# A change to a kernel

A Trainium2 kernel in raw Bass. Each change is traced through the code before it is run; then its result is given, and at the end why.

## The inputs

From the reference program:

~~~python
kernel_name = 'mk_conv_preact_d1_conv_nchw128_13a5b9'
~~~

The reference program's inputs, by name, type and shape:

~~~text
x: float32 [2, 128, 256, 256]
L0_conv_D: float32 [1, 128]
L0_conv_A_re0: float32 [128, 64]
L0_conv_A_im0: float32 [128, 64]
L0_conv_C_re0: float32 [2, 128, 64]
L0_conv_C_im0: float32 [2, 128, 64]
L0_conv_log_dt0: float32 [128]
L0_conv_A_re1: float32 [128, 64]
L0_conv_A_im1: float32 [128, 64]
L0_conv_C_re1: float32 [2, 128, 64]
L0_conv_C_im1: float32 [2, 128, 64]
L0_conv_log_dt1: float32 [128]
~~~

## The kernel

This version passes the check below. Parts that the changes do not touch are left out, as marked.

~~~python
import math
from contextlib import ExitStack
import concourse.bass as bass
from concourse import mybir
ALU = mybir.AluOpType
ACT = mybir.ActivationFunctionType
AX = mybir.AxisListType
F32 = mybir.dt.float32
F16 = mybir.dt.float16
I32 = mybir.dt.int32
P = 128
B, C, L = 2, 128, 256
N = 64
GC = 4
# ... lines 15 to 17 left out
LOW, HIGH = 32, 8
# ... lines 19 to 24 left out
MAGIC = 1.5 * 2 ** 23
TWO_PI = 2.0 * math.pi
TP1 = 6.28125
TP2 = float(round((TWO_PI - TP1) * 2 ** 22) / 2 ** 22)
TP3 = TWO_PI - TP1 - TP2
# ... lines 30 to 32 left out
CHAIN_LEAD = 5
STAT_LEAD = 7
BODY = 8
W_COLS = L + 2
def conv_block(nc, x, D, A_re, A_im, C_re, C_im, log_dt, out):
    x_v = x.rearrange("b (g c) (p s) w -> b g p c (s w)", c=GC, s=2)
    out_v = out.rearrange("b (g c) (p s) w -> b g p c (s w)", c=GC, s=2)
    v_dram = nc.dram_tensor("v_rows", [C, 4, 2 * L], F16, kind="Internal")
    y_dram = nc.dram_tensor("y_factor", [2, C // 2], F32, kind="Internal")
    ctx = ExitStack()
    with ctx:
        def sb(name, shape, dt=F32, where=ctx):
            return where.enter_context(nc.sbuf_tensor(name, shape, dt))
        def pb(name, shape, where=ctx):
            return where.enter_context(nc.psum_tensor(name, shape, F32))
        def sem(name):
            return ctx.enter_context(nc.semaphore(name))
        x_sb = sb("x_sb", [P, 4, GC, 2 * L])
        W = sb("W", [P, 2, GC * 4, W_COLS], F16)
        d_bc = sb("d_bc", [P, C])
        y_bc = sb("y_bc", [P, C])
# ... lines 54 to 106 stand in the diff
        genp.close()
        genq = ExitStack()
        p_rows = pb("p_rows", [C // 2, 2, HIGH, P], where=genq)
        genq.close()
        z_ps = pb("z_ps", [P, 2, 2, 512])
        y_ps = pb("y_ps", [P, 2, 512])
        st_ps = pb("st_ps", [P, 512])
# ... lines 114 to 130 stand in the diff
        s_mode = sem("mode_sums_in_psum")
# ... lines 132 to 137 stand in the diff
        s_ybc = sem("y_factor_broadcast")
        x_loaded = [sem(f"x_loaded{i}") for i in range(4)]
        w_loaded = [sem(f"w_loaded{i}") for i in range(2)]
        stored = [sem(f"stored{i}") for i in range(4)]
        bn_done = sem("bn_done")
        agg_done = sem("agg_done")
        mean_ps = sem("mean_ps")
        negm_done = sem("negm_done")
        dev_done = sem("dev_done")
        var_ps = sem("var_ps")
        ve_done = sem("ve_done")
        sd_done = sem("sd_done")
        rec_done = sem("rec_done")
# ... lines 151 to 156 stand in the diff
        t_done = sem("t_done")
        s1_done = sem("first_product_done")
# ... lines 159 to 163 left out
        TURNS = PAIRS // BODY
        def exists(it, j):
            return not isinstance(it, int) or 0 <= BODY * it + j < PAIRS
# ... lines 167 to 173 stand in the diff
                    step(it, j)
            for j in range(BODY):
                step(TURNS - 1, j)
        @block.sync
        def _(sp):
            with nc.allow_non_contiguous_dma(reason="two numbers per channel"):
                for a in range(2):
                    sp.dma_start(ldt[:, a:a + 1], log_dt[a].rearrange("(h o) -> h o", o=1)).then_inc(s_in, 16)
            for a in range(2):
# ... lines 183 to 190 stand in the diff
            def load_w(slot, g):
                rows = bass.AP(v_dram, g * (GC * 4 * 2 * L), [[2, P], [2 * L, GC * 4], [1, W_COLS]])
# ... lines 193 to 199 stand in the diff
                sp.dma_start(y_dram.ap().rearrange("e h -> h e"), yf[:, :]).then_inc(s_vout, 16)
            sp.wait_ge(s_vout, 32)
            load_w(0, 0)
            sp.dma_start(y_bc[:, :], y_dram.ap().rearrange("e h -> (e h)").partition_broadcast(P)
                         ).then_inc(s_ybc, 16)
# ... lines 205 to 229 left out
        def _(pool):
            pool.memset(ident[:, :], 0.0).then_inc(s_const, 1)
            pool.memset(ones_neg[:, :], -1.0 / P).then_inc(s_const, 1)
            pool.memset(ones_pos[:, :], 1.0 / P).then_inc(s_const, 1)
            pool.memset(eps_gn[:, :], GN_EPS).then_inc(s_const, 1)
            pool.wait_ge(s_const, 4)
            pool.affine_select(out=ident[:, :], in_=ident[:, :], compare_op=ALU.not_equal, fill=1.0,
                               base=0, pattern=[[-1, P]], channel_multiplier=1).then_inc(s_const, 1)
# ... lines 238 to 250 stand in the diff
                n = it * 4 + (4 * dit + v)
# ... lines 252 to 259 stand in the diff
                pool.wait_ge(nw_done, n * 4 + 1)
                pool.tensor_tensor(t[1], t[0], ve[:, k:k + 1], ALU.mult).then_inc(nw_done, 1)
                pool.wait_ge(nw_done, n * 4 + 2)
                pool.nop(nofuse=True)
                pool.tensor_scalar(t[2], t[1], -0.5, 1.5, ALU.mult, ALU.add).then_inc(nw_done, 1)
# ... lines 265 to 268 left out
                pool.nop(nofuse=True)
                pool.tensor_scalar(coef[:, v, 0:1], r, U_SCALE, None, ALU.mult).then_inc(coef_done, 1)
                pool.tensor_scalar(coef[:, v, 1:2], r, m, U_SCALE, ALU.mult, ALU.mult).then_inc(coef_done, 1)
                pool.tensor_scalar(coef[:, v, 2:2 + GC], d_unit[:, k, :], r, 1.0,
# ... lines 273 to 279 stand in the diff
                    v = jj // 2 % 4
                    pool.wait_ge(xh_done, n + 1)
                    pool.wait_ge(s1_done, least(n - 3))
                    pool.tensor_tensor(xl[:, jj % 4], u_sb[:, jj % 4], xh[:, jj % 4], ALU.subtract
                                       ).then_inc(xl_done, 1)
                    pool.wait_ge(stored[v], least(it * 16 + 16 * (jj // BODY)))
                    pool.nop(nofuse=True)
                    for c in (2 * (jj % 2), 2 * (jj % 2) + 1):
# ... lines 288 to 339 stand in the diff
                                   x_sb[:, v, c:c + 2, :].rearrange("p c (s q t) -> p (c s) t q", s=2, t=2),
                                   ACT.Identity, bias=coef[:, v, 1:2], scale=coef[:, v, 0:1]).then_inc(u_done, 1)
# ... lines 342 to 347 stand in the diff
                    act.wait_ge(s1_done, m + 2)
# ... lines 349 to 400 stand in the diff
                    if jj % 4 == 0:
                        pe.wait_ge(w_loaded[w], it * 16 + 16 * (jj // BODY) + 16)
                    pe.wait_ge(xl_done, it * BODY + j + 2)
                    for i in range(2):
                        row = 4 * (2 * (jj % 2) + i)
                        for t in range(2):
                            n_mm = 0
                            for s in range(2):
                                for u, half in ((xh, 0), (xh, 1), (xl, 0)):
                                    ins = pe.matmul(z_ps[:, jj % 2, i, L * t:L * t + L], u[:, jj % 4, 2 * i + s, t, :],
# ... lines 411 to 421 stand in the diff
                    for i in range(2):
                        row = 4 * (2 * (j % 2) + i) + 2
                        pe.wait_ge(y_free, it * (2 * BODY) + 2 * j + i + 1)
                        for s in range(2):
                            n_mm = 0
                            for t in range(2):
                                for z, half in ((zh, 0), (zh, 1), (zl, 0)):
                                    ins = pe.matmul(y_ps[:, i, L * s:L * s + L], z[:, j % 2, 2 * i + t, s, :],
# ... lines 430 to 435 stand in the diff
            count = [0]
            def chain(ins):
                count[0] += 1
                ins.then_inc(s_v, 1)
                dve.wait_ge(s_v, count[0])
            def exp_parts(src, res, power, w):
# ... lines 442 to 445 left out
                chain(dve.scalar_tensor_tensor(r, k, -LN2_HI, r, ALU.mult, ALU.add))
                chain(dve.scalar_tensor_tensor(r, k, -LN2_LO, r, ALU.mult, ALU.add))
                chain(dve.tensor_scalar(power.bitcast(I32), k, 127.0, float(2 ** 23), ALU.add, ALU.mult))
# ... lines 449 to 542 stand in the diff
                for a in range(2):
                    dst = v_view[:, :, a, c, :, :].rearrange("p e a b -> p a e b")
# ... lines 545 to 550 left out
            chain(dve.reciprocal(rl1[:, :], l1[:, :]))
            chain(dve.tensor_scalar(rl1[:, :], rl1[:, :], T_SCALE, None, ALU.mult))
            l1_v = l1[:, :].rearrange("p (e x) -> p x e", e=2)
# ... lines 554 to 579 stand in the diff
                    z_v = z_ps[:, k].rearrange("p i (a r t) -> p (i a) t r", a=2, t=2)
                    for s in range(2):
# ... lines 582 to 601 stand in the diff
        "L0_conv_C_re0", "L0_conv_C_re1", "L0_conv_C_im0", "L0_conv_C_im1",
        "L0_conv_log_dt0", "L0_conv_log_dt1"]
def kernel(**inputs):
# ... lines 605 to 609 left out
    for name in _INS:
        a = np.ascontiguousarray(inputs[name])
        arrays[f"in_{name}"] = a
        args.append(nc.dram_tensor(f"in_{name}", a.shape, mybir.dt.from_np(a.dtype), kind="ExternalInput").ap())
    out = nc.dram_tensor("out", (B, C, L, L), F32, kind="ExternalOutput").ap()
    x, d, ar0, ar1, ai0, ai1, cr0, cr1, ci0, ci1, l0, l1 = args
# ... lines 616 to 618 left out
~~~

## The check

Each version is built for the chip and then run in the instruction-level simulator with its race detector on. The run must end, and the outputs must be finite and agree with the reference within bounds. A version can fail by a data race, a semaphore race, a deadlock, NaN or inf, wrong values, a read of memory that it has not written, or a refusal by the build. The simulator fills memory that was never written with NaN and refuses most reads of bytes that still belong to an earlier tile.

## Change 1, to the kernel above

~~~diff
--- before.py
+++ after.py
@@ -54,53 +54,61 @@
         ones_neg = sb("ones_neg", [P, P])
         ones_pos = sb("ones_pos", [P, P])
         eps_gn = sb("eps_gn", [P, 1])
+        bst = sb("bst", [P, 2, GC, 6])
+        mv = sb("mv", [P, 2, 2])
+        negm = sb("negm", [P, 2])
+        dev = sb("dev", [P, 2, 2])
+        ve = sb("ve", [P, 2])
+        sd = sb("sd", [P, 2])
+        r0 = sb("r0", [P, 2])
+        nw = sb("nw", [P, 2, 4])
+        d_unit = sb("d_unit", [P, 2, GC])
+        coef = sb("coef", [P, 4, 2 + 2 * GC])
+        y_unit = sb("y_unit", [P, 4, GC])
+        turned = sb("turned", [P, 14, P])
+        ident = sb("ident", [P, P])
+        swap = sb("swap", [P, P])
+        phase = sb("phase", [P, 1])
         gen = ExitStack()
+        whole = sb("whole", [P, 2, HIGH, 2 * P], where=gen)
+        mod_hi = sb("mod_hi", [P, HIGH, 2 * P], where=gen)
+        srcs = sb("srcs", [P, 14, 2, N], where=gen)
         a_in = sb("a_in", [P, 2, 2, N], where=gen)
         c_in = sb("c_in", [P, 2, 2, 2, N], where=gen)
         ldt = sb("ldt", [P, 2], where=gen)
         dt = sb("dt", [P, 2], where=gen)
         dt_pow = sb("dt_pow", [P, 2], where=gen)
         xz = sb("xz", [P, 2 * N], where=gen)
-        th = sb("th", [P, 2 * N], where=gen)
-        tau = sb("tau", [P, 2 * N], where=gen)
+        th = sb("th", [P, 2, 2 * N], where=gen)
+        tau = sb("tau", [P, 2, 2 * N], where=gen)
+        turns = sb("turns", [P, 2, 2 * N], where=gen)
         em = sb("em", [P, 2 * N], where=gen)
+        ep = sb("ep", [P, 2 * N], where=gen)
         sin1 = sb("sin1", [P, 2 * N], where=gen)
         sinh = sb("sinh", [P, 2 * N], where=gen)
-        wk = sb("wk", [P, 8, 2 * N], where=gen)
-        srcs = sb("srcs", [P, 14, 2, N], where=gen)
-        turned = sb("turned", [P, 14, P], where=gen)
-        ident = sb("ident", [P, P], where=gen)
-        swap = sb("swap", [P, P], where=gen)
-        phase = sb("phase", [P, 1], where=gen)
+        wk = sb("wk", [P, 3, 2 * N], where=gen)
+        kw = sb("kw", [P, 12, 2 * N], where=gen)
+        kc = sb("kc", [P, 6, 2, 2 * N], where=gen)
+        mod_lo = sb("mod_lo", [P, LOW, 2 * P], where=gen)
         tab = sb("tab", [P, LOW + HIGH, 2 * P], where=gen)
-        mod = sb("mod", [P, LOW + HIGH, 2 * P], where=gen)
-        whole = sb("whole", [P, 2, HIGH, 2 * P], where=gen)
-        g_a = mod[:, 8:24, :].rearrange("p (c a) h -> p c a h", c=2)
-        g_b = mod[:, 24:40, :].rearrange("p (c a) h -> p c a h", c=2)
-        gb = sb("gb", [P, C // 2, 2, HIGH], where=gen)
-        g32 = sb("g32", [C // 2, 4, 2 * L], where=gen)
-        gabs = sb("gabs", [C // 2, 2 * L], where=gen)
-        l1 = sb("l1", [C // 2, 4], where=gen)
-        rl1 = sb("rl1", [C // 2, 4], where=gen)
-        yf = sb("yf", [C // 2, 2], where=gen)
-        v16 = sb("v16", [C // 2, 4, 2, 2 * L], F16, where=gen)
+        g_a = mod_lo[:, 0:16, :].rearrange("p (c a) h -> p c a h", c=2)
+        g_b = mod_lo[:, 16:32, :].rearrange("p (c a) h -> p c a h", c=2)
+        gb = tab[:, 20:24, :].rearrange("p t h -> p (t h)").rearrange("p (h c a) -> p h c a", c=2, a=HIGH)
+        H2 = C // 2
+        g32 = tab[0:H2, 0:8, :].rearrange("p t h -> p (t h)").rearrange("p (r m) -> p r m", r=4)
+        v16 = tab[0:H2, 8:16, :].rearrange("p t h -> p (t h)").bitcast(F16).rearrange(
+            "p (r l m) -> p r l m", r=4, l=2)
+        gabs = tab[0:H2, 16:18, :].rearrange("p t h -> p (t h)")
+        l1 = sb("l1", [H2, 4], where=gen)
+        rl1 = sb("rl1", [H2, 4], where=gen)
+        yf = sb("yf", [H2, 2], where=gen)
         gen.close()
         u_sb = sb("u_sb", [P, 4, 4, 2, P])
         xh = sb("xh", [P, 4, 4, 2, P], F16)
         xl = sb("xl", [P, 4, 4, 2, P], F16)
+        t_sb = sb("t_sb", [P, 4, GC, 2 * L])
         zh = sb("zh", [P, 2, 4, 2, P], F16)
         zl = sb("zl", [P, 2, 4, 2, P], F16)
-        t_sb = sb("t_sb", [P, 4, GC, 2 * L])
-        bst = sb("bst", [P, 2, GC, 6])
-        mv = sb("mv", [P, 2, 2])
-        negm = sb("negm", [P, 2])
-        dev = sb("dev", [P, 2])
-        ve = sb("ve", [P, 2])
-        sd = sb("sd", [P, 2])
-        r0 = sb("r0", [P, 2])
-        nw = sb("nw", [P, 2, 4])
-        d_unit = sb("d_unit", [P, 2, GC])
-        coef = sb("coef", [P, 4, 2 + 3 * GC])
         genp = ExitStack()
         p_turn = pb("p_turn", [P, 4, 512], where=genp)
         p_mode = pb("p_mode", [P, C // 2, 2 * HIGH], where=genp)
@@ -114,17 +122,24 @@
         s_in = sem("params_loaded")
         s_dbc = sem("d_broadcast")
         s_const = sem("constants_ready")
+        s_phase = sem("phase_ready")
         s_v = sem("vector_chain")
         s_tau = sem("tau_ready")
+        s_em = sem("em_ready")
+        s_k = sem("mode_factor_chain")
+        s_den = sem("denominator_ready")
+        s_rden = sem("reciprocal_ready")
         s_sin = sem("mode_sines_ready")
         s_srcs = sem("srcs_ready")
         s_turn = sem("turned_in_psum")
         s_turned = sem("turned_in_sbuf")
         s_mod = sem("moduli_ready")
+        s_turns = sem("turns_ready")
         s_whole = sem("whole_turns_ready")
         s_frac = sem("fractions_ready")
         s_sine = sem("sines_ready")
         s_tab = sem("tables_ready")
+        s_fpool = sem("pool_fractions_ready")
         s_swap = sem("exchanged_in_psum")
         s_ga = sem("g_a_ready")
         s_g = sem("g_ready")
@@ -132,6 +147,7 @@
         s_gb = sem("mode_sums_in_sbuf")
         s_rows = sem("rows_in_psum")
         s_g32 = sem("rows_in_sbuf")
+        s_hi = sem("v_hi_ready")
         s_l1 = sem("absolute_sums_ready")
         s_v16 = sem("v_rows_ready")
         s_vout = sem("v_rows_stored")
@@ -151,6 +167,7 @@
         nw_done = sem("newton_chain")
         du_done = sem("d_unit_done")
         coef_done = sem("coef_done")
+        y_done = sem("y_unit_done")
         u_done = sem("u_done")
         xh_done = sem("xh_done")
         xl_done = sem("xl_done")
@@ -167,7 +184,7 @@
         def least(value):
             return max(value, 0) if isinstance(value, int) else value
         def run_steps(eng, step):
-            for j in range(-STAT_LEAD, BODY):
+            for j in range(-1, BODY):
                 step(0, j)
             with eng.Fori(1, TURNS - 1) as it:
                 for j in range(BODY):
@@ -183,8 +200,8 @@
                 sp.dma_start(a_in[:, 0, a, :], A_re[a]).then_inc(s_in, 16)
                 sp.dma_start(a_in[:, 1, a, :], A_im[a]).then_inc(s_in, 16)
             for a in range(2):
-                sp.dma_start(c_in[:, :, 0, a, :], C_re[a].rearrange("c h n -> h c n")).then_inc(s_in, 16)
-                sp.dma_start(c_in[:, :, 1, a, :], C_im[a].rearrange("c h n -> h c n")).then_inc(s_in, 16)
+                sp.dma_start(c_in[:, 0, :, a, :], C_re[a].rearrange("c h n -> h c n")).then_inc(s_in, 16)
+                sp.dma_start(c_in[:, 1, :, a, :], C_im[a].rearrange("c h n -> h c n")).then_inc(s_in, 16)
             sp.dma_start(d_bc[:, :], D.partition_broadcast(P)).then_inc(s_dbc, 16)
             def load_x(v, g):
                 sp.dma_start(x_sb[:, v, :, :], x_v[v % 2, g]).then_inc(x_loaded[v], 16)
@@ -193,7 +210,7 @@
                 sp.dma_start(W[:, slot, :, :], rows).then_inc(w_loaded[slot], 16)
             for v in range(4):
                 load_x(v, v // 2)
-            sp.wait_ge(s_v16, 9)
+            sp.wait_ge(s_v16, 5)
             sp.dma_start(v_dram.ap().rearrange("(e h) r m -> h e (r m)", e=2),
                          v16[:, :, :, :].rearrange("h (e a) l m -> h e (a l m)", e=2)).then_inc(s_vout, 16)
             with nc.allow_non_contiguous_dma(reason="one number per channel"):
@@ -238,13 +255,57 @@
             pool.wait_ge(s_const, 5)
             pool.tensor_copy(swap[:, 0:N], ident[:, N:P]).then_inc(s_const, 1)
             pool.tensor_copy(swap[:, N:P], ident[:, 0:N]).then_inc(s_const, 1)
-            pool.wait_ge(s_turned, 4)
-            pool.wait_ge(s_tab, 5)
+            count = [0]
+            def after(*instructions):
+                for ins in instructions:
+                    ins.then_inc(s_k, 1)
+                count[0] += len(instructions)
+                pool.wait_ge(s_k, count[0])
+            def tt(out, a, b, op):
+                return pool.tensor_tensor(out, a, b, op)
+            k = [kw[:, i, :] for i in range(12)]
+            a_re = a_in[:, 0].rearrange("p a n -> p (a n)")
+            a_im = a_in[:, 1].rearrange("p a n -> p (a n)")
+            pool.wait_ge(s_in, 160)
+            after(tt(k[0], a_re, a_re, ALU.mult), tt(k[1], a_im, a_im, ALU.mult))
+            tt(k[2], k[0], k[1], ALU.add).then_inc(s_den, 1)
+            pool.wait_ge(s_sin, 1)
+            after(tt(k[3], sinh[:, :], sinh[:, :], ALU.mult))
+            after(pool.tensor_scalar(k[3], k[3], -2.0, 0.0, ALU.mult, ALU.add))
+            pool.wait_ge(s_em, 2)
+            after(tt(k[4], ep[:, :], k[3], ALU.mult), tt(k[5], ep[:, :], sin1[:, :], ALU.mult))
+            after(tt(k[4], k[4], em[:, :], ALU.add))
+            after(tt(k[6], k[4], a_re, ALU.mult), tt(k[7], k[5], a_im, ALU.mult),
+                  tt(k[8], k[5], a_re, ALU.mult), tt(k[9], k[4], a_im, ALU.mult))
+            after(tt(k[6], k[6], k[7], ALU.add), tt(k[8], k[8], k[9], ALU.subtract))
+            pool.wait_ge(s_rden, 1)
+            after(tt(k[10], k[6], k[2], ALU.mult), tt(k[11], k[8], k[2], ALU.mult))
+            after(pool.tensor_scalar(k[10], k[10], 2.0, 0.0, ALU.mult, ALU.add),
+                  pool.tensor_scalar(k[11], k[11], 2.0, 0.0, ALU.mult, ALU.add))
+            c_re = c_in[:, 0].rearrange("p c a n -> p c (a n)")
+            c_im = c_in[:, 1].rearrange("p c a n -> p c (a n)")
+            q_re = k[10].unsqueeze(1).to_broadcast([P, 2, 2 * N])
+            q_im = k[11].unsqueeze(1).to_broadcast([P, 2, 2 * N])
+            after(tt(kc[:, 0], c_re, q_re, ALU.mult), tt(kc[:, 1], c_im, q_im, ALU.mult),
+                  tt(kc[:, 2], c_re, q_im, ALU.mult), tt(kc[:, 3], c_im, q_re, ALU.mult))
+            after(tt(kc[:, 4], kc[:, 0], kc[:, 1], ALU.subtract), tt(kc[:, 5], kc[:, 2], kc[:, 3], ALU.add))
+            k_re = kc[:, 4].rearrange("p c (a n) -> p (c a) n", a=2)
+            k_im = kc[:, 5].rearrange("p c (a n) -> p (c a) n", a=2)
+            after(pool.tensor_copy(srcs[:, 6:10, 0, :], k_re),
+                  pool.tensor_scalar(srcs[:, 6:10, 1, :], k_re, -1.0, 0.0, ALU.mult, ALU.add),
+                  pool.tensor_scalar(srcs[:, 10:14, 0, :], k_im, -1.0, 0.0, ALU.mult, ALU.add),
+                  pool.tensor_scalar(srcs[:, 10:14, 1, :], k_im, -1.0, 0.0, ALU.mult, ALU.add))
+            pool.engine_nop().then_inc(s_srcs, 1)
+            for c in (1, 2):
+                pool.wait_ge(s_whole, c)
+                part = tab[:, 8 * c:8 * c + 8, :]
+                tt(part, part, whole[:, c % 2], ALU.subtract).then_inc(s_fpool, 1)
+            pool.wait_ge(s_turned, 5)
+            pool.wait_ge(s_tab, 4)
             for c in range(2):
                 k_a = turned[:, 6 + 2 * c:8 + 2 * c, :].rearrange("p a h -> p (a h)")
-                pool.tensor_tensor(g_a[:, c, :, :], tab[:, 0:HIGH, :],
-                                   k_a.unsqueeze(1).to_broadcast([P, HIGH, 2 * P]), ALU.mult).then_inc(s_ga, 1)
-            pool.wait_ge(s_ybc, 16)
+                tt(g_a[:, c, :, :], tab[:, 0:HIGH, :],
+                   k_a.unsqueeze(1).to_broadcast([P, HIGH, 2 * P]), ALU.mult).then_inc(s_ga, 1)
             pool.wait_ge(s_dbc, 16)
             def newton(it, v, dit):
                 k = v % 2
@@ -252,8 +313,6 @@
                 g = it * 2 + (2 * dit + v // 2)
                 t = [nw[:, k, i:i + 1] for i in range(4)]
                 m, r = negm[:, k:k + 1], t[3]
-                pool.tensor_copy(coef[:, v, 2 + 2 * GC:2 + 3 * GC],
-                                 y_bc[:, bass.ds(g * GC, GC)]).then_inc(coef_done, 1)
                 pool.tensor_copy(d_unit[:, k, :], d_bc[:, bass.ds(g * GC, GC)]).then_inc(du_done, 1)
                 pool.wait_ge(rec_done, n + 1)
                 pool.tensor_tensor(t[0], r0[:, k:k + 1], r0[:, k:k + 1], ALU.mult).then_inc(nw_done, 1)
@@ -273,7 +332,7 @@
                                    ALU.mult, ALU.add).then_inc(coef_done, 1)
                 pool.tensor_scalar(coef[:, v, 2 + GC:2 + 2 * GC], d_unit[:, k, :], r, m,
                                    ALU.mult, ALU.mult).then_inc(coef_done, 1)
-            def step(it, j):
+            def split(it, j):
                 if exists(it, j + SPLIT_LEAD):
                     jj = j + SPLIT_LEAD
                     n = it * BODY + jj
@@ -288,52 +347,73 @@
                         ins = pool.tensor_scalar(t_sb[:, v, c, :], x_sb[:, v, c, :], coef[:, v, 2 + c:3 + c],
                                                  coef[:, v, 2 + GC + c:3 + GC + c], ALU.mult, ALU.add)
                     ins.then_inc(t_done, 1)
+            def unit_scalars(it, j):
                 if j % 2 and exists(it, j + CHAIN_LEAD):
                     newton(it, (j + CHAIN_LEAD) // 2 % 4, (j + CHAIN_LEAD) // BODY)
+            def y_scalars(it, j):
+                if j % 2 and exists(it, j + 1):
+                    g = it * 2 + (j + 1) // 4
+                    pool.tensor_copy(y_unit[:, (j + 1) // 2 % 4, :], y_bc[:, bass.ds(g * GC, GC)]
+                                     ).then_inc(y_done, 1)
+            def step(it, j):
+                if not (isinstance(it, int) and BODY * it + j < 0):
+                    split(it, j)
+                unit_scalars(it, j)
+                y_scalars(it, j)
+            for j in (-5, -3):
+                unit_scalars(0, j)
+            for j in (-3, -2, -1):
+                split(0, j)
+            pool.wait_ge(s_ybc, 16)
             run_steps(pool, step)
         @block.scalar
         def _(act):
             act.wait_ge(s_tau, 1)
-            act.activation(sin1[:, :], tau[:, :], ACT.Sin, scale=TWO_PI)
-            act.activation(sinh[:, :], tau[:, :], ACT.Sin, scale=math.pi).then_inc(s_sin, 1)
-            for i, rows in enumerate(((0, 4), (4, 6), (6, 8), (8, 12), (12, 14))):
-                if i in (0, 2):
-                    act.wait_ge(s_turn, 1 + i // 2)
-                r, e = rows
-                act.activation(turned[:, r:e, :], p_turn[:, r // 4, 128 * (r % 4):128 * (r % 4) + 128 * (e - r)]
-                               .rearrange("p (r h) -> p r h", h=P), ACT.Copy).then_inc(s_turned, 1)
-                if i == 1:
-                    act.wait_ge(s_turned, 2)
-                    x_t = turned[:, 4:6, :].rearrange("p a h -> p (a h)")
-                    for b in range(HIGH + LOW):
-                        times = float(LOW * b if b < HIGH else b - HIGH)
-                        act.activation(mod[:, b, :], x_t, ACT.Exp, scale=times).then_inc(s_mod, 1)
-            for c in range(5):
-                act.wait_ge(s_frac, c + 1)
+            act.activation(sin1[:, :], tau[:, 0, :], ACT.Sin, scale=TWO_PI)
+            act.activation(sinh[:, :], tau[:, 0, :], ACT.Sin, scale=math.pi).then_inc(s_sin, 1)
+            def copy_turned(rows):
+                for r, e in rows:
+                    act.activation(turned[:, r:e, :], p_turn[:, r // 4, 128 * (r % 4):128 * (r % 4) + 128 * (e - r)]
+                                   .rearrange("p (r h) -> p r h", h=P), ACT.Copy).then_inc(s_turned, 1)
+            act.wait_ge(s_turn, 1)
+            copy_turned(((0, 4), (4, 6)))
+            act.wait_ge(s_turned, 2)
+            x_t = turned[:, 4:6, :].rearrange("p a h -> p (a h)")
+            for b in range(HIGH):
+                act.activation(mod_hi[:, b, :], x_t, ACT.Exp, scale=float(LOW * b)).then_inc(s_mod, 1)
+            act.wait_ge(s_phase, 2)
+            for b in range(16, LOW):
+                act.activation(tab[:, HIGH + b, :], turned[:, 0:2, :].rearrange("p a h -> p (a h)"),
+                               ACT.Identity, scale=float(b), bias=phase[:, 0:1]).then_inc(s_turns, 1)
+            for b in range(LOW):
+                act.activation(mod_lo[:, b, :], x_t, ACT.Exp, scale=float(b)).then_inc(s_mod, 1)
+            act.wait_ge(s_turn, 2)
+            copy_turned(((6, 8), (8, 12), (12, 14)))
+            for c in (0, 1, 3, 2, 4):
+                if c in (1, 2):
+                    act.wait_ge(s_fpool, c)
+                else:
+                    act.wait_ge(s_frac, 1 + c // 2)
                 part = tab[:, 8 * c:8 * c + 8, :]
                 act.activation(part, part, ACT.Sin, scale=TWO_PI).then_inc(s_sine, 1)
-            act.wait_ge(s_mode, 1)
-            act.activation(gb[:, :, :, :], p_mode[:, :, :], ACT.Copy).then_inc(s_gb, 1)
-            act.wait_ge(s_g32, 4)
-            for r in range(4):
-                if r:
-                    act.wait_ge(s_l1, r)
-                act.activation(gabs[:, :], g32[:, r, :], ACT.Abs, accum_out=l1[:, r:r + 1]).then_inc(s_l1, 1)
-            def step(it, j):
-                chain = j % 2 and exists(it, j + CHAIN_LEAD)
-                if chain:
+            def mean_and_deviation(it, j):
+                if j % 2 and exists(it, j + CHAIN_LEAD):
                     k = (j + CHAIN_LEAD) // 2 % 2
                     n = it * 4 + (j + CHAIN_LEAD) // 2
                     act.wait_ge(mean_ps, n + 1)
                     act.activation(negm[:, k:k + 1], st_ps[:, 2 * k:2 * k + 1], ACT.Copy).then_inc(negm_done, 1)
                     act.wait_ge(negm_done, n + 1)
-                    act.activation(dev[:, k:k + 1], mv[:, k, 0:1], ACT.Square, bias=negm[:, k:k + 1]
+                    act.activation(dev[:, k, 0:1], mv[:, k, 0:1], ACT.Square, bias=negm[:, k:k + 1]
                                    ).then_inc(dev_done, 1)
+                    act.wait_ge(dev_done, n * 2 + 1)
+                    act.activation(dev[:, k, 1:2], dev[:, k, 0:1], ACT.Identity, bias=mv[:, k, 1:2]
+                                   ).then_inc(dev_done, 1)
+            def split(it, j):
                 if exists(it, j + SPLIT_LEAD):
                     jj = j + SPLIT_LEAD
                     m = it * BODY + jj
                     v = jj // 2 % 4
-                    act.wait_ge(coef_done, it * (5 * 4) + (5 * (jj // 2) + 5))
+                    act.wait_ge(coef_done, it * (4 * 4) + (4 * (jj // 2) + 4))
                     act.wait_ge(xl_done, least(m - 3))
                     c = 2 * (jj % 2)
                     act.activation(u_sb[:, jj % 4],
@@ -342,6 +422,7 @@
                     act.wait_ge(u_done, m + 1)
                     act.wait_ge(s1_done, least(m - 3))
                     act.activation(xh[:, jj % 4], u_sb[:, jj % 4], ACT.Copy).then_inc(xh_done, 1)
+            def z_hi(it, j):
                 if exists(it, j + 1):
                     m = it * BODY + j
                     z = (j + 1) % 2
@@ -349,52 +430,52 @@
                     act.wait_ge(s2_done, least(m * 2))
                     act.activation(zh[:, z], z_ps[:, z].rearrange("p i (a r t) -> p (i a) t r", a=2, t=2)
                                    [:, :, ::-1, ::-1], ACT.Copy, scale=Z_SCALE).then_inc(zh_done, 1)
-                if chain:
+            def root(it, j):
+                if j % 2 and exists(it, j + CHAIN_LEAD):
+                    k = (j + CHAIN_LEAD) // 2 % 2
+                    n = it * 4 + (j + CHAIN_LEAD) // 2
                     act.wait_ge(var_ps, n + 1)
                     act.activation(ve[:, k:k + 1], st_ps[:, 2 * k + 1:2 * k + 2], ACT.Identity,
                                    bias=eps_gn[:, 0:1]).then_inc(ve_done, 1)
                     act.wait_ge(ve_done, n + 1)
                     act.activation(sd[:, k:k + 1], ve[:, k:k + 1], ACT.Sqrt).then_inc(sd_done, 1)
+            def step(it, j):
+                mean_and_deviation(it, j)
+                if not (isinstance(it, int) and BODY * it + j < 0):
+                    split(it, j)
+                z_hi(it, j)
+                root(it, j)
+            for j in (-5, -3):
+                mean_and_deviation(0, j)
+                root(0, j)
+            for j in (-3, -2, -1):
+                split(0, j)
+            act.wait_ge(s_mode, 1)
+            act.activation(gb, p_mode[:, :, :], ACT.Copy).then_inc(s_gb, 1)
+            act.wait_ge(s_g32, 4)
+            for r in range(4):
+                if r:
+                    act.wait_ge(s_l1, r)
+                act.activation(gabs, g32[:, r, :], ACT.Abs, accum_out=l1[:, r:r + 1]).then_inc(s_l1, 1)
+            act.wait_ge(s_v16, 1)
+            for r in range(4):
+                act.activation(v16[:, r, 0, :], g32[:, r, :], ACT.Copy, scale=rl1[:, r:r + 1]).then_inc(s_hi, 1)
             run_steps(act, step)
         @block.tensor
         def _(pe):
-            pe.wait_ge(s_const, 7)
-            for i, rows in enumerate((range(6), range(6, 14))):
-                pe.wait_ge(s_srcs, i + 1)
-                if i == 1:
-                    pe.wait_ge(s_turned, 2)
-                for r in rows:
-                    ins = pe.transpose(p_turn[:, r // 4, 128 * (r % 4):128 * (r % 4) + 128],
-                                       srcs[:, r].rearrange("p a n -> p (a n)"), ident[:, :])
-                ins.then_inc(s_turn, 1)
-            pe.wait_ge(s_tab, 1)
-            pe.wait_ge(s_turned, 5)
-            for i in range(4):
-                ins = pe.matmul(p_turn[:, i, :], swap[:, :],
-                                tab[:, 2 * i:2 * i + 2, :].rearrange("p a h -> p (a h)"), start=True, stop=True)
-            ins.then_inc(s_swap, 1)
-            pe.wait_ge(s_g, 2)
-            pe.wait_ge(s_tab, 5)
-            for a in range(2):
-                for h in range(C):
-                    q, hs = 32 * (2 * a + h // (C // 2)), h % (C // 2)
-                    ins = pe.matmul(p_mode[q:q + 32, hs, :], tab[:, HIGH:, a * P + h],
-                                    g_b[:, :, :, a * P + h], start=True, stop=True)
-            ins.then_inc(s_mode, 1)
-            pe.wait_ge(s_gb, 1)
-            for c in range(2):
-                for a in range(HIGH):
-                    ins = pe.transpose(p_rows[:, c, a, :], gb[:, :, c, a], ident[:, :])
-            ins.then_inc(s_rows, 1)
-            pe.wait_ge(s_g32, 4)
-            def step(it, j):
-                chain = j % 2 and exists(it, j + CHAIN_LEAD)
-                if chain:
+            def means(it, j):
+                if j % 2 and exists(it, j + CHAIN_LEAD):
                     k = (j + CHAIN_LEAD) // 2 % 2
-                    n = it * 4 + (j + CHAIN_LEAD) // 2
-                    pe.wait_ge(agg_done, n + 1)
+                    pe.wait_ge(agg_done, it * 4 + (j + CHAIN_LEAD) // 2 + 1)
                     pe.matmul(st_ps[:, 2 * k:2 * k + 1], ones_neg[:, :], mv[:, k, 0:1],
                               start=True, stop=True).then_inc(mean_ps, 1)
+            def variances(it, j):
+                if j % 2 and exists(it, j + CHAIN_LEAD):
+                    k = (j + CHAIN_LEAD) // 2 % 2
+                    pe.wait_ge(dev_done, it * 8 + 2 * ((j + CHAIN_LEAD) // 2) + 2)
+                    pe.matmul(st_ps[:, 2 * k + 1:2 * k + 2], ones_pos[:, :], dev[:, k, 1:2],
+                              start=True, stop=True).then_inc(var_ps, 1)
+            def first_product(it, j):
                 if exists(it, j + 1):
                     jj = j + 1
                     w = jj // 4 % 2
@@ -411,11 +492,7 @@
                                                     W[:, w, row + half, s:s + L], start=n_mm == 0, stop=n_mm == 5)
                                     n_mm += 1
                     ins.then_inc(s1_done, 1)
-                if chain:
-                    pe.wait_ge(dev_done, n + 1)
-                    pe.matmul(st_ps[:, 2 * k + 1:2 * k + 2], ones_pos[:, :], dev[:, k:k + 1], start=True, stop=False)
-                    pe.matmul(st_ps[:, 2 * k + 1:2 * k + 2], ones_pos[:, :], mv[:, k, 1:2],
-                              start=False, stop=True).then_inc(var_ps, 1)
+            def second_product(it, j):
                 if exists(it, j):
                     w = j // 4 % 2
                     pe.wait_ge(zl_done, it * BODY + j + 1)
@@ -430,6 +507,45 @@
                                                     W[:, w, row + half, t:t + L], start=n_mm == 0, stop=n_mm == 5)
                                     n_mm += 1
                         ins.then_inc(s2_done, 1)
+            pe.wait_ge(s_const, 7)
+            for i, rows in enumerate((range(6), range(6, 14))):
+                pe.wait_ge(s_srcs, i + 4)
+                if i == 1:
+                    pe.wait_ge(s_turned, 2)
+                for r in rows:
+                    ins = pe.transpose(p_turn[:, r // 4, 128 * (r % 4):128 * (r % 4) + 128],
+                                       srcs[:, r].rearrange("p a n -> p (a n)"), ident[:, :])
+                ins.then_inc(s_turn, 1)
+            pe.wait_ge(s_tab, 1)
+            pe.wait_ge(s_turned, 5)
+            for i in range(4):
+                ins = pe.matmul(p_turn[:, i, :], swap[:, :],
+                                tab[:, 2 * i:2 * i + 2, :].rearrange("p a h -> p (a h)"), start=True, stop=True)
+            ins.then_inc(s_swap, 1)
+            for j in (-5, -3):
+                if j == -3:
+                    pe.wait_ge(ve_done, 1)
+                means(0, j)
+                variances(0, j)
+            pe.wait_ge(s_tab, 5)
+            for a in range(2):
+                pe.wait_ge(s_g, 2 * a + 2)
+                for h in range(C):
+                    q, hs = 32 * (2 * a + h // (C // 2)), h % (C // 2)
+                    ins = pe.matmul(p_mode[q:q + 32, hs, :], tab[:, HIGH:, a * P + h],
+                                    g_b[:, :, :, a * P + h], start=True, stop=True)
+            ins.then_inc(s_mode, 1)
+            pe.wait_ge(s_gb, 1)
+            for c in range(2):
+                for a in range(HIGH):
+                    ins = pe.transpose(p_rows[:, c, a, :], gb[:, :, c, a], ident[:, :])
+            ins.then_inc(s_rows, 1)
+            pe.wait_ge(s_g32, 4)
+            def step(it, j):
+                means(it, j)
+                first_product(it, j)
+                variances(it, j)
+                second_product(it, j)
             run_steps(pe, step)
         @block.vector
         def _(dve):
@@ -449,94 +565,98 @@
                 chain(dve.tensor_scalar(res, r, 1.0 / 5040.0, None, ALU.mult))
                 for f in (720.0, 120.0, 24.0, 6.0, 2.0, 1.0):
                     chain(dve.scalar_tensor_tensor(res, res, 1.0 / f, r, ALU.add, ALU.mult))
-            w0, w1, w2, w3, w4, w5, w6, w7 = (wk[:, i, :] for i in range(8))
-            chain(dve.memset(phase[0:N, :], 0.25))
-            chain(dve.memset(phase[N:P, :], 0.0))
-            dve.wait_ge(s_in, 32 + 64 + 64)
+            def sums(it, j):
+                if exists(it, j + STAT_LEAD):
+                    jj = j + STAT_LEAD
+                    v, k, c = jj // 2 % 4, jj // 2 % 2, 2 * (jj % 2)
+                    if c == 0:
+                        dve.wait_ge(x_loaded[v], it * 16 + 16 * (jj // BODY) + 16)
+                    for i in range(2):
+                        dve.bn_stats(bst[:, k, c + i, :], x_sb[:, v, c + i, :]).then_inc(bn_done, 1)
+                    if c == 2:
+                        dve.wait_ge(bn_done, it * (2 * BODY) + 2 * jj + 2)
+                        dve.nop(nofuse=True)
+                        dve.bn_aggr(mv[:, k, :], bst[:, k].rearrange("p c s -> p (c s)")).then_inc(agg_done, 1)
+            def root_reciprocal(it, j):
+                if j % 2 and exists(it, j + CHAIN_LEAD):
+                    k = (j + CHAIN_LEAD) // 2 % 2
+                    dve.wait_ge(sd_done, it * 4 + (j + CHAIN_LEAD) // 2 + 1)
+                    dve.reciprocal(r0[:, k:k + 1], sd[:, k:k + 1]).then_inc(rec_done, 1)
+            w0, w1, w2 = (wk[:, i, :] for i in range(3))
+            dve.memset(phase[0:N, :], 0.25).then_inc(s_phase, 1)
+            dve.memset(phase[N:P, :], 0.0).then_inc(s_phase, 1)
+            dve.wait_ge(s_in, 160)
             exp_parts(ldt[:, :], dt[:, :], dt_pow[:, :], (wk[:, 0, 0:2], wk[:, 1, 0:2]))
             chain(dve.scalar_tensor_tensor(dt[:, :], dt[:, :], 1.0, dt_pow[:, :], ALU.add, ALU.mult))
             for a in range(2):
                 dve.tensor_scalar(xz[:, a * N:a * N + N], a_in[:, 0, a, :], dt[:, a:a + 1], None, ALU.mult)
-                chain(dve.tensor_scalar(th[:, a * N:a * N + N], a_in[:, 1, a, :], dt[:, a:a + 1], None, ALU.mult))
-            chain(dve.tensor_scalar(w0, th[:, :], 1.0 / TWO_PI, MAGIC, ALU.mult, ALU.add))
-            chain(dve.tensor_scalar(w0, w0, MAGIC, None, ALU.subtract))
-            chain(dve.scalar_tensor_tensor(w1, w0, -TP1, th[:, :], ALU.mult, ALU.add))
-            chain(dve.scalar_tensor_tensor(w1, w0, -TP2, w1, ALU.mult, ALU.add))
-            chain(dve.scalar_tensor_tensor(w1, w0, -TP3, w1, ALU.mult, ALU.add))
-            chain(dve.tensor_scalar(w1, w1, 1.0 / TWO_PI, -0.5, ALU.mult, ALU.max))
-            chain(dve.tensor_scalar(tau[:, :], w1, 0.5, None, ALU.min))
-            dve.engine_nop().then_inc(s_tau, 1)
-            chain(dve.tensor_scalar(w0, tau[:, :], float(LOW), MAGIC, ALU.mult, ALU.add))
-            chain(dve.tensor_scalar(w0, w0, MAGIC, None, ALU.subtract))
+                dve.tensor_scalar(th[:, 0, a * N:a * N + N], a_in[:, 1, a, :], dt[:, a:a + 1], None, ALU.mult)
+                chain(dve.tensor_scalar(th[:, 1, a * N:a * N + N], a_in[:, 1, a, :], dt[:, a:a + 1], float(LOW),
+                                        ALU.mult, ALU.mult))
+            chain(dve.tensor_scalar(turns[:, :, :], th[:, :, :], 1.0 / TWO_PI, MAGIC, ALU.mult, ALU.add))
+            chain(dve.tensor_scalar(turns[:, :, :], turns[:, :, :], MAGIC, None, ALU.subtract))
+            chain(dve.scalar_tensor_tensor(tau[:, :, :], turns[:, :, :], -TP1, th[:, :, :], ALU.mult, ALU.add))
+            chain(dve.scalar_tensor_tensor(tau[:, :, :], turns[:, :, :], -TP2, tau[:, :, :], ALU.mult, ALU.add))
+            chain(dve.scalar_tensor_tensor(tau[:, :, :], turns[:, :, :], -TP3, tau[:, :, :], ALU.mult, ALU.add))
+            chain(dve.tensor_scalar(tau[:, :, :], tau[:, :, :], 1.0 / TWO_PI, -0.5, ALU.mult, ALU.max))
+            dve.tensor_scalar(tau[:, :, :], tau[:, :, :], 0.5, None, ALU.min).then_inc(s_tau, 1)
+            dve.wait_ge(s_tau, 1)
             for h in range(2):
-                dve.tensor_copy(srcs[:, 0:2, h, :], tau[:, :].rearrange("p (a n) -> p a n", a=2))
-                dve.tensor_copy(srcs[:, 4:6, h, :], xz[:, :].rearrange("p (a n) -> p a n", a=2))
-                ins = dve.scalar_tensor_tensor(srcs[:, 2:4, h, :], tau[:, :].rearrange("p (a n) -> p a n", a=2),
-                                               float(LOW), w0.rearrange("p (a n) -> p a n", a=2),
-                                               ALU.mult, ALU.subtract)
-            ins.then_inc(s_srcs, 1)
+                dve.tensor_copy(srcs[:, 0:4, h, :], tau[:, :, :].rearrange("p l (a n) -> p (l a) n", a=2)
+                                ).then_inc(s_srcs, 1)
+                dve.tensor_copy(srcs[:, 4:6, h, :], xz[:, :].rearrange("p (a n) -> p a n", a=2)
+                                ).then_inc(s_srcs, 1)
             exp_parts(xz[:, :], em[:, :], w2, (w0, w1))
             chain(dve.tensor_tensor(em[:, :], em[:, :], w2, ALU.mult))
+            dve.tensor_tensor(ep[:, :], em[:, :], w2, ALU.add).then_inc(s_em, 1)
             chain(dve.scalar_tensor_tensor(em[:, :], w2, -1.0, em[:, :], ALU.add, ALU.add))
-            dve.wait_ge(s_sin, 1)
-            chain(dve.scalar_tensor_tensor(w0, sinh[:, :], -2.0, sinh[:, :], ALU.mult, ALU.mult))
-            chain(dve.scalar_tensor_tensor(w3, em[:, :], 1.0, w0, ALU.add, ALU.mult))
-            chain(dve.tensor_tensor(w3, w3, em[:, :], ALU.add))
-            chain(dve.scalar_tensor_tensor(w4, em[:, :], 1.0, sin1[:, :], ALU.add, ALU.mult))
-            a_re = a_in[:, 0].rearrange("p a n -> p (a n)")
-            a_im = a_in[:, 1].rearrange("p a n -> p (a n)")
-            chain(dve.tensor_tensor(w0, a_re, a_re, ALU.mult))
-            chain(dve.tensor_tensor(w1, a_im, a_im, ALU.mult))
-            chain(dve.tensor_tensor(w0, w0, w1, ALU.add))
-            chain(dve.reciprocal(w0, w0))
-            chain(dve.tensor_tensor(w1, w3, a_re, ALU.mult))
-            chain(dve.tensor_tensor(w2, w4, a_im, ALU.mult))
-            chain(dve.tensor_tensor(w1, w1, w2, ALU.add))
-            chain(dve.scalar_tensor_tensor(w5, w1, 2.0, w0, ALU.mult, ALU.mult))
-            chain(dve.tensor_tensor(w1, w4, a_re, ALU.mult))
-            chain(dve.tensor_tensor(w2, w3, a_im, ALU.mult))
-            chain(dve.tensor_tensor(w1, w1, w2, ALU.subtract))
-            chain(dve.scalar_tensor_tensor(w6, w1, 2.0, w0, ALU.mult, ALU.mult))
-            for c in range(2):
-                c_re = c_in[:, c, 0].rearrange("p a n -> p (a n)")
-                c_im = c_in[:, c, 1].rearrange("p a n -> p (a n)")
-                chain(dve.tensor_tensor(w0, c_re, w5, ALU.mult))
-                chain(dve.tensor_tensor(w1, c_im, w6, ALU.mult))
-                chain(dve.tensor_tensor(w2, w0, w1, ALU.subtract))
-                chain(dve.tensor_tensor(w0, c_re, w6, ALU.mult))
-                chain(dve.tensor_tensor(w1, c_im, w5, ALU.mult))
-                chain(dve.tensor_tensor(w3, w0, w1, ALU.add))
-                k_re = w2.rearrange("p (a n) -> p a n", a=2)
-                k_im = w3.rearrange("p (a n) -> p a n", a=2)
-                a_row, b_row = 6 + 2 * c, 10 + 2 * c
-                dve.tensor_copy(srcs[:, a_row:a_row + 2, 0, :], k_re)
-                dve.tensor_scalar(srcs[:, a_row:a_row + 2, 1, :], k_re, -1.0, None, ALU.mult)
-                dve.tensor_scalar(srcs[:, b_row:b_row + 2, 0, :], k_im, -1.0, None, ALU.mult)
-                chain(dve.tensor_scalar(srcs[:, b_row:b_row + 2, 1, :], k_im, -1.0, None, ALU.mult))
-            dve.engine_nop().then_inc(s_srcs, 1)
+            dve.wait_ge(s_den, 1)
+            dve.reciprocal(kw[:, 2, :], kw[:, 2, :]).then_inc(s_rden, 1)
+            dve.engine_nop().then_inc(s_em, 1)
             dve.wait_ge(s_turned, 2)
+            dve.wait_ge(s_phase, 2)
             for c in range(5):
-                src = turned[:, (2 if c == 0 else 0):(4 if c == 0 else 2), :].rearrange("p a h -> p (a h)")
-                for b in range(8):
-                    ins = dve.tensor_scalar(tab[:, 8 * c + b, :], src, float(b if c == 0 else 8 * (c - 1) + b),
-                                            phase[:, 0:1], ALU.mult, ALU.add)
-                chain(ins)
                 part = tab[:, 8 * c:8 * c + 8, :]
-                chain(dve.tensor_scalar(whole[:, c % 2], part, MAGIC, MAGIC, ALU.add, ALU.subtract))
-                dve.tensor_tensor(part, part, whole[:, c % 2], ALU.subtract).then_inc(s_frac, 1)
-            for c in range(5):
-                dve.wait_ge(s_sine, c + 1)
+                if c < 3:
+                    src = turned[:, (2 if c == 0 else 0):(4 if c == 0 else 2), :].rearrange("p a h -> p (a h)")
+                    for b in range(8):
+                        ins = dve.tensor_scalar(tab[:, 8 * c + b, :], src, float(b if c == 0 else 8 * (c - 1) + b),
+                                                phase[:, 0:1], ALU.mult, ALU.add)
+                    chain(ins)
+                else:
+                    dve.wait_ge(s_turns, 8 * (c - 2))
+                    dve.wait_ge(s_fpool, c - 2)
+                ins = dve.tensor_scalar(whole[:, c % 2], part, MAGIC, MAGIC, ALU.add, ALU.subtract)
+                if c in (1, 2):
+                    ins.then_inc(s_whole, 1)
+                else:
+                    chain(ins)
+                    dve.tensor_tensor(part, part, whole[:, c % 2], ALU.subtract).then_inc(s_frac, 1)
+            for j in range(-STAT_LEAD, -3):
+                sums(0, j)
+            for n, c in enumerate((0, 1, 3, 2, 4)):
+                dve.wait_ge(s_sine, n + 1)
                 dve.wait_ge(s_mod, 8 * c + 8)
                 part = tab[:, 8 * c:8 * c + 8, :]
-                dve.tensor_tensor(part, part, mod[:, 8 * c:8 * c + 8, :], ALU.mult).then_inc(s_tab, 1)
+                m = mod_hi[:, :, :] if c == 0 else mod_lo[:, 8 * c - 8:8 * c, :]
+                dve.tensor_tensor(part, part, m, ALU.mult).then_inc(s_tab, 1)
+            root_reciprocal(0, -5)
+            dve.wait_ge(s_tab, 5)
             dve.wait_ge(s_swap, 1)
-            dve.wait_ge(s_tab, 5)
-            for c in range(2):
-                k_b = turned[:, 10 + 2 * c:12 + 2 * c, :].rearrange("p a h -> p (a h)")
-                chain(dve.tensor_tensor(g_b[:, c, :, :], p_turn[:, :, :].rearrange("p i (a h) -> p (i a) h", a=2),
-                                        k_b.unsqueeze(1).to_broadcast([P, HIGH, 2 * P]), ALU.mult))
-                dve.wait_ge(s_ga, c + 1)
-                dve.tensor_tensor(g_b[:, c, :, :], g_b[:, c, :, :], g_a[:, c, :, :], ALU.add).then_inc(s_g, 1)
+            e_x = p_turn[:, :, :].rearrange("p i (b h) -> p (i b) h", b=2)
+            for a in range(2):
+                cols = slice(a * P, a * P + P)
+                for c in range(2):
+                    k_b = turned[:, 10 + 2 * c + a, :]
+                    chain(dve.tensor_tensor(g_b[:, c, :, cols], e_x[:, :, cols],
+                                            k_b.unsqueeze(1).to_broadcast([P, HIGH, P]), ALU.mult))
+                    dve.wait_ge(s_ga, c + 1)
+                    dve.tensor_tensor(g_b[:, c, :, cols], g_b[:, c, :, cols], g_a[:, c, :, cols], ALU.add
+                                      ).then_inc(s_g, 1)
+                if a == 0:
+                    root_reciprocal(0, -3)
+            sums(0, -3)
+            sums(0, -2)
             dve.wait_ge(s_rows, 1)
             v_view = g32[:, :, :].rearrange("p (e x) (d a b) -> p e x d a b", e=2, d=2, a=HIGH)
             for c in range(2):
@@ -554,26 +674,12 @@
             dve.scalar_tensor_tensor(yf[:, :], l1_v[:, 0, :], Y_SCALE, l1_v[:, 1, :], ALU.mult, ALU.mult
                                      ).then_inc(s_v16, 1)
             for r in range(4):
-                dve.tensor_scalar(v16[:, r, 0, :], g32[:, r, :], rl1[:, r:r + 1], None, ALU.mult
-                                  ).then_inc(s_v16, 1)
-            for r in range(4):
-                dve.wait_ge(s_v16, r + 2)
+                dve.wait_ge(s_hi, r + 1)
                 dve.scalar_tensor_tensor(v16[:, r, 1, :], g32[:, r, :], rl1[:, r:r + 1], v16[:, r, 0, :],
                                          ALU.mult, ALU.subtract).then_inc(s_v16, 1)
             dve.wait_ge(s_vout, 32)
             dve.engine_nop().then_inc(y_free, 2)
-            def step(it, j):
-                if exists(it, j + STAT_LEAD):
-                    jj = j + STAT_LEAD
-                    v, k, c = jj // 2 % 4, jj // 2 % 2, 2 * (jj % 2)
-                    if c == 0:
-                        dve.wait_ge(x_loaded[v], it * 16 + 16 * (jj // BODY) + 16)
-                    for i in range(2):
-                        dve.bn_stats(bst[:, k, c + i, :], x_sb[:, v, c + i, :]).then_inc(bn_done, 1)
-                    if c == 2:
-                        dve.wait_ge(bn_done, it * (2 * BODY) + 2 * jj + 2)
-                        dve.nop(nofuse=True)
-                        dve.bn_aggr(mv[:, k, :], bst[:, k].rearrange("p c s -> p (c s)")).then_inc(agg_done, 1)
+            def z_lo(it, j):
                 if exists(it, j + 1):
                     k = (j + 1) % 2
                     dve.wait_ge(zh_done, it * BODY + j + 2)
@@ -582,20 +688,23 @@
                         ins = dve.scalar_tensor_tensor(zl[:, k, :, s, :], z_v[:, :, 1 - s, ::-1], Z_SCALE,
                                                        zh[:, k, :, s, :], ALU.mult, ALU.subtract)
                     ins.then_inc(zl_done, 1)
-                if j % 2 and exists(it, j + CHAIN_LEAD):
-                    k = (j + CHAIN_LEAD) // 2 % 2
-                    dve.wait_ge(sd_done, it * 4 + (j + CHAIN_LEAD) // 2 + 1)
-                    dve.reciprocal(r0[:, k:k + 1], sd[:, k:k + 1]).then_inc(rec_done, 1)
+            def results(it, j):
                 if exists(it, j):
                     v = j // 2 % 4
                     dve.wait_ge(t_done, it * BODY + j + 1)
+                    dve.wait_ge(y_done, it * 4 + j // 2 + 1)
                     for i in range(2):
                         c = 2 * (j % 2) + i
                         t_v = t_sb[:, v, c, :].rearrange("p (s w) -> p s w", s=2)
                         y_v = y_ps[:, i, :].rearrange("p (s w) -> p s w", s=2)[:, :, ::-1]
                         dve.wait_ge(s2_done, it * (2 * BODY) + 2 * j + i + 1)
-                        dve.scalar_tensor_tensor(t_v, y_v, coef[:, v, 2 + 2 * GC + c:3 + 2 * GC + c], t_v,
+                        dve.scalar_tensor_tensor(t_v, y_v, y_unit[:, v, c:c + 1], t_v,
                                                  ALU.mult, ALU.add).then_inc(y_free, 1)
+            def step(it, j):
+                sums(it, j)
+                z_lo(it, j)
+                root_reciprocal(it, j)
+                results(it, j)
             run_steps(dve, step)
     return nc
 _INS = ["x", "L0_conv_D", "L0_conv_A_re0", "L0_conv_A_re1", "L0_conv_A_im0", "L0_conv_A_im1",
~~~

### Trace

1. Hunks in order.
- SBUF: `bst`…`coef`, `turned`, `ident`, `swap`, `phase` and new `y_unit` sit above `gen`. `mod` splits into `mod_hi`, `mod_lo`; `kw`, `kc`, `turns`, `ep` are new. `gb`, `g32`, `v16`, `gabs` become views of `tab`. `t_sb` moves before `zh`.
- New semaphores `s_phase`, `s_em`, `s_k`, `s_den`, `s_rden`, `s_turns`, `s_fpool`, `s_hi`, `y_done`.
- `run_steps` starts at -1.
- `c_in` axes swapped; SP waits `s_v16` 5.
- Pool: mode-factor chain, fractions for c=1,2, prologue `newton` and `split`, `y_scalars`.
- ACT: rows of `tab`, sine order (0,1,3,2,4), prologue statistics, `v16` high half.
- PE: one variance matmul, prologue, new `s_srcs` and `s_g` values.
- DVE: doubled `tau`, `ep`, four `s_srcs` increments, `g_b` by halves, `y_done` wait.

2. SBUF space per partition. `gen`: `whole` 16384, `mod_hi` 8192, `srcs` 7168, `a_in` 1024, `c_in` 2048, `xz` 512, `th`/`tau`/`turns` 3072, four 512-byte tiles 2048, `wk` 1536, `kw` 6144, `kc` 6144, `mod_lo` 32768, `tab` 40960: about 128,050. Persistent: `x_sb` 32768, `W` 2·16·258·2 = 16512, four 512-byte tiles, `turned` 7168, `ident` and `swap` 1024, small tiles under 600: about 60,100. Total about 188,200 bytes, well under the roughly 208 KiB usable that the Trainium skill's "SBUF — State Buffer" gives.

3. Overlay of prologue writes on `gen`, with allocation in declaration order. `u_sb` is 16384 bytes over `whole`; `xh` 8192 over `mod_hi`; `xl` 8192 over `srcs` and `a_in` (7168 + 1024); `t_sb` covers 32768–65536: `c_in` to `kc` (ending near 54,300) and the first 11,200 bytes of `mod_lo`, inside `g_a`. `tab` starts near 87,050, beyond `zl` (ends 73,728). Do early splits collide with live data? `SPLIT_LEAD` is defined in lines left out; the prologue (-3,-2,-1) fits 3. ACT `split` waits `coef_done` ≥ 4, which needs `rec_done` ≥ 1 from `root_reciprocal(0, -5)`, issued after the five table multiplies. The last reader of `whole` (c=4, `s_frac` 3) precedes `s_sine` 5, which DVE waited for. `mod_hi` was read by the first multiply, whose `s_tab` increment Pool waited for (`s_tab` 4) before `newton`. `srcs` was released through `s_turn` 2. Pool `split` for jj=0,1 writes `t_sb[:, 0]` (32768–40960), dead small tiles. jj=2 writes `t_sb[:, 1, 0:2]` (40960–45056), within `sinh`, `wk`, `kw`, all read before `s_srcs` 5. No Pool `split` write reaches `g_a` before `s_ybc`. Closed.

4. `s_srcs`. DVE:
`for h in range(2): dve.tensor_copy(srcs[:, 0:4, h, :], ...).then_inc(s_srcs, 1); dve.tensor_copy(srcs[:, 4:6, h, :], ...).then_inc(s_srcs, 1)` gives four increments. Pool adds `pool.engine_nop().then_inc(s_srcs, 1)`. PE waits 4, then 5. Can Pool's increment fill the count of 4? Pool first passes `wait_ge(s_em, 2)`; the first `s_em` increment follows two `chain` sequences issued after the copies. The Trainium skill's "PSUM — Partial Sum Buffer" states that the VectorE queue is strict FIFO, and the chain waits complete later instructions. So the four DVE increments come first. The Pool nop follows `after(...)`, which waits for the four `srcs` writes.

5. `s_em`. `ep` increments to 1; `chain` on `em` waits for completion; the nop brings 2. Is `tensor_tensor(ep, em, w2, add)` ordered with the next instruction, which overwrites `em`? This is a same-engine read followed by a write in FIFO order with no semaphore wait between; the skill's measured hazard concerns read-after-write, and on write-after-read it does not say. It stays as a residual risk. The same holds for Pool's in-place `k[2]` after `s_den`, which is closed by `s_rden`. `xz` is written without increment but the `chain` after it covers it.

6. Fractions. DVE c=0 uses `whole[:,0]`, `s_frac` 1. c=1 writes `whole[:,1]`, `s_whole` 1; c=2 writes `whole[:,0]` after `chain` of its own multiplies, `s_whole` 2. c=3 waits `s_turns` 8 and `s_fpool` 1 before rewriting `whole[:,1]`; c=4 waits 16 and 2. `s_frac` is 2 at c=3 and 3 at c=4; ACT waits 1 + 3//2 = 2 and 1 + 4//2 = 3. ACT writes rows 8+b for b=16..31, that is 24..39, with scale b = 8(c-1)+b′. Values agree. `s_mod`: 8 high, then 32 low; part c waits 8c+8 ≤ 40.

7. `s_tab` order is c = 0,1,3,2,4. Pool waits 4 and then writes `g_a` = `mod_lo[0:16]`, read by c=1 and c=2, the second and fourth multiplies. Closed by that 4. `g_b` = `mod_lo[16:32]` is written after `s_tab` 5. Pool's `k_a` needs `s_turned` 3; it waits 5.

8. Deadlock in the preamble? Pool needs `s_rden`, `s_em`, both before DVE's `s_turned` 2 wait; PE's first transposes need only DVE. Pool's fractions follow its chain, which needs `s_sin` only. ACT's `s_turn` 2 needs Pool's `s_srcs` 5, available before DVE needs sines. PE prologue: `agg_done` 1, 2 come from `sums` j=-7..-4 (jj=0..3). ACT n=0: `sd_done` 1; n=1 runs without `rec_done`. DVE `s_ga` arrives before Pool's `newton`. `root_reciprocal(0,-3)` precedes `s_g` 3, 4 and waits on ACT, whose root needs PE's prologue, ahead of PE's `s_g` waits. ACT `split` jj=2 waits `coef_done` 8 from the second `newton`; then `s_mode`. No cycle.

9. PSUM. Shown sizes: `p_turn` banks 0–3, `p_mode` 64·16·4 = 4096 bytes, banks 4–5; `st_ps` follows `z_ps` (4) and `y_ps` (2) in bank 6. Does PE write bank 6 while ACT reads it? n=0: mean write, ACT read, `dev_done` 2, variance write, ACT read, `ve_done` 1, then PE's `wait_ge(ve_done, 1)`. Serial. `first_product(0,-1)` follows `s_g32` 4.

10. `mv` reuse. `sums(0,-2)` (jj=5) rewrites `mv[:,0]`. Its readers were PE and ACT at n=0, both before `sd_done` 1, which DVE waited for. `sums(0,0)` rewrites `mv[:,1]` after `sd_done` 2. `dev_done` now counts two per unit: waits n·2+1 and 8·it + 2m + 2 match.

11. Views of `tab`. `gb` (rows 20:24, 1024 floats) is written after `s_mode`, the last PE read of `tab`. `g32` (rows 0:8) follows `s_rows`; Pool's read finished by `s_ga` 2. `v16` rows 8:16 hold 4096 halves = 4·2·512. `s_v16`: `yf` 1, plus four = 5; ACT waits 1, after `rl1` chains. The low half waits `s_hi` r+1, so 5 implies all high halves. `y_free` still waits `s_vout` 32.

12. `y_unit`. Step j=-1 writes slot 0 with g=0; j=1 slot 1, g=0; j=3 slot 2, g=1; j=7 slot 0, g=2(it+1). `results` waits 4·it + j//2 + 1: j=0 needs 1, j=2 needs 2. Overwrite of slot 0 at j=7: last read by `results` j=1. Pool's `split` at j=5 (jj=8, v=0) waited `stored[0]` for that unit's store; the SP loop is left out. `coef_done` is four per `newton`, matching 16·it + 4(jj//2) + 4.

13. Values. `em = w2·res`, `ep = em + w2`, then `em + w2 − 1`: `ep` equals the old `em + 1`. `k[10]`, `k[11]` match `w5`, `w6`. Rows (c a) 6:10 and 10:14 match the old layout. `tau[:,1]` reduces 32·th, scaled by a power of two. `dev[:,k,1]` = square + variance equals the old two-matmul sum.

14. Weighing. No certain fault appears. The riskiest new access is the early `split` writing `u_sb`, `xh` over `whole`, `mod_hi`, closed by `act.wait_ge(coef_done, ...)` through `rec_done` and `pool.wait_ge(s_tab, 4)`. Residual risks are the unwaited overwrite of `em` in step 5 and the two-engine `s_srcs`. A pass is forecast.

Verdict before the run: it passes the check (chance of passing: 57 in 100).

### Result

The version passed the check.

## Why change 1 passed

A near version failed with a data race:

~~~text
PsumBankConflict: PSUM bank conflict (core 0): Activation READ(st_ps) and the earlier PE WRITE(st_ps) both use PSUM bank 6, partitions 0-31, and nothing orders them: the earlier instruction is PE instruction #21 and engine Activation is only synchronized with PE instructions through #20.
Prior Instruction I-1339 :  PE Matmult wait:S[agg_done]>=2 out=[dt.float32@st_ps_set+2:[[512, 128], [1, 1]]] in=[dt.float32@mv_set+2:[[4, 128], [1, 1]], dt.float32@ones_neg_set:[[128, 128], [1, 128]]] start_tensor_calc=True stop_tensor_calc=True tile_size=(128, 128) tile_position=(0, 0)  update:S[mean_ps]++1
[cut]
~~~

From that version to this one:

~~~diff
--- before.py
+++ after.py
@@ -524,4 +524,6 @@
             ins.then_inc(s_swap, 1)
             for j in (-5, -3):
+                if j == -3:
+                    pe.wait_ge(ve_done, 1)
                 means(0, j)
                 variances(0, j)
~~~

The weakest place was PSUM bank 6, which holds all of `st_ps`. The rule comes from the Trainium skill's "PSUM — Partial Sum Buffer": two engines on one bank × quadrant collide even at disjoint columns. The message applies the same rule.

In the kernel before the change, DVE's step j=-5 waited on `sd_done` 1 before the `bn_aggr` at j=-4. So `agg_done` 2 implied that ACT had finished reading unit 0's variance. The change issues `sums` for j=-7..-4 ahead of `root_reciprocal(0, -5)`, which removes that order.

The near version shows the effect. I-1339 waits only on `agg_done` ≥ 2 and writes `st_ps_set+2`, so it is `means(0, -3)`. Fourteen transposes and four swap matmuls make 18; unit 0's mean and variance are 19 and 20, and this matmul is 21, matching the message. The cut message does not name the ACT read, but only unit 0's `ve` activation on `st_ps[:, 1:2]` fits: it waited on `var_ps` 1, that is PE #20, while the `negm` reads of units 0 and 1 wait on #19 and #21.

`pe.wait_ge(ve_done, 1)` holds that matmul until the read completes. Later units keep the old order: `agg_done` 3 comes from `sums(0, -2)`, issued after `root_reciprocal(0, -3)` waited on `sd_done` 2. Behaviour on a chip is not run.

The trace in hindsight. The forecast was right. Step 9 decided it through `wait_ge(ve_done, 1)`; step 14 ranked the `gen` overlay riskier.

Step 3, "within `sinh`, `wk`, `kw`": `sinh` ends near 40,470, so 40960–45056 covers only `wk` and `kw`. Step 5, "Pool's in-place `k[2]`": the in-place write is DVE's reciprocal, ordered by `s_den`. Step 7, "`k_a` needs `s_turned` 3": c=1 reads rows 8:10, the fourth copy, so 4; the wait of 5 covers it. Step 8, "which needs `s_sin` only": Pool's chain also waits on `s_in`, `s_em` and `s_rden`, as that step's first sentence partly says, and its fractions wait on `s_whole`; "need only DVE" leaves out PE's wait on Pool's `s_const` 7. No cycle follows from either.

The simulator accepted the `em` overwrite and the two-engine `s_srcs`; the chip is not run. Steps 3 and 12 rested on a guessed `SPLIT_LEAD`, step 12 on the left-out SP loop, steps 3 and 9 on assumed allocation order.

To carry over. When early trips are peeled out of a pipelined loop and reordered, list the orderings that came indirectly through another engine's program order, and recheck each PE write against other engines' reads of the same PSUM bank, even at different columns.
